# A change to a kernel

A Trainium2 kernel in raw Bass. Each change is traced through the code before it is run; then its result is given, and at the end why.

## The inputs

From the reference program:

~~~python
kernel_name = 'mk_adj_resnorm_d2_adj_r2_55b89d'
~~~

The reference program's inputs, by name, type and shape:

~~~text
x: float32 [8, 1024, 384]
adj: float32 [8, 1024, 1024]
L0_gnn_wq: float32 [384, 384]
L0_gnn_bq: float32 [384]
L0_gnn_wk: float32 [384, 384]
L0_gnn_bk: float32 [384]
L0_gnn_wv: float32 [384, 384]
L0_gnn_bv: float32 [384]
L0_gnn_wo: float32 [384, 384]
L0_gnn_bo: float32 [384]
L0_gnn_w1: float32 [384, 1536]
L0_gnn_b1: float32 [1536]
L0_gnn_w2: float32 [1536, 384]
L0_gnn_b2: float32 [384]
L0_gnn_alpha1: float32 [384]
L0_gnn_gamma1: float32 [384]
L0_gnn_alpha2: float32 [384]
L0_gnn_gamma2: float32 [384]
L1_gnn_Wq: float32 [384, 384]
L1_gnn_bq: float32 [384]
L1_gnn_Wk: float32 [384, 384]
L1_gnn_bk: float32 [384]
L1_gnn_Wv: float32 [384, 384]
L1_gnn_bv: float32 [384]
L1_gnn_beta: float32 []
~~~

## The kernel

This version passes the check below. Parts that the changes do not touch are left out, as marked.

~~~python
from contextlib import ExitStack
import concourse.bass as bass
from concourse import mybir
F32 = mybir.dt.float32
F32R = mybir.dt.float32r
ALU = mybir.AluOpType
ACT = mybir.ActivationFunctionType
P = 128
B, N, D = 8, 1024, 384
FF = 1536
QT = N // P
KT = D // P
CH = 512
NC = N // CH
TPC = CH // P
FT = FF // P
HEADS = (8, 12)
HD = (D // HEADS[0], D // HEADS[1])
GROUP = (2, 4)
VCOL = (64, 32)
RMS_EPS, LN_EPS = 1e-6, 1e-5
MASKED = -9e15
BIG = 3.0e38
STEPS = [QT * h for h in HEADS]
STEP0 = [0, STEPS[0]]
NSTEP = sum(STEPS)
GROUPS = [STEPS[l] // GROUP[l] for l in (0, 1)]
GROUP0 = [0, GROUPS[0]]
NGROUP = sum(GROUPS)
XT_UNITS, QK_UNITS, V_UNITS = KT * NC, KT * 2 * NC, QT
PROJ = XT_UNITS + QK_UNITS + V_UNITS
SPLIT = XT_UNITS + QK_UNITS
TR = 2 * NC * KT
HU = NC * FT
ROOTS = 4 * QT
LN_LAG = 6
def head_pieces(layer, m):
    hd, out, d = HD[layer], [], m * P
    while d < (m + 1) * P:
        n = min(hd - d % hd, (m + 1) * P - d)
        out.append((d - m * P, d // hd, d % hd, n))
        d += n
    return out
def stack_copies(layer, is_k):
    if layer == 0:
        return [(0, 1, 0), (0, 1, 48), (1, 2, 0), (1, 2, 48)] if is_k else [(0, 0, 0), (1, 0, 48)]
    return [(0, 1, 0), (0, 1, 32), (1, 1, 64)] if is_k else [(0, 0, 0), (1, 0, 32), (0, 0, 64)]
def stack_dmas(layer, m, is_k):
    return len(head_pieces(layer, m)) * len(stack_copies(layer, is_k))
def staged(layer, m, is_k):
    n = sum(stack_dmas(0, i, is_k) for i in range(KT)) if layer else 0
    return n + sum(stack_dmas(layer, i, is_k) for i in range(m + 1))
def gnn_kernel(nc, x, adj, wq0, bq0, wk0, bk0, wv0, bv0, wo, bo, w1, b1, w2, b2, al1, ga1, al2, ga2,
               wq1, bq1, wk1, bk1, wv1, bv1, beta, out):
    with ExitStack() as ctx:
        def sb(name, shape, dt=F32, at=ctx):
            return at.enter_context(nc.sbuf_tensor(name, shape, dt))
        def sem(name):
            return ctx.enter_context(nc.semaphore(name))
        def dram(name, shape):
            return nc.dram_tensor(name, shape, F32, kind="Internal").ap()
# ... lines 62 to 65 left out
        X = sb("X", [P, QT, D])
        O = sb("O", [P, QT, D])
        V = sb("V", [P, QT, D])
# ... lines 69 to 74 left out
        betac, powc, epsr, epsl = (small[:, 4 * KT + FT + i:4 * KT + FT + i + 1] for i in range(4))
        ident = sb("ident", [P, P])
        nmax = sb("nmax", [P, QT, HEADS[1]])
        rsum = sb("rsum", [P, QT, HEADS[1]])
        OT = sb("OT", [P, 2, P])
# ... lines 80 to 85 left out
        stg = sb("stg", [P, 2, 2, N], F32R, proj)
        xT = sb("xT", [P, 2, KT, N], F32R, proj)
        wqk = sb("wqk", [P, 4, 2 * KT * P], F32R, proj)
        wv = sb("wv", [P, 2, KT, D], F32R, proj)
        proj.close()
        attn = ExitStack()
        A = sb("A", [P, 3, N], at=attn)
        maskt = sb("maskt", [P, N], at=attn)
        PT = sb("PT", [P, 8, QT, P], at=attn)
        T = sb("T", [P, 3, N], at=attn)
        attn.close()
        ffn = ExitStack()
        hT = sb("hT", [P, 2, 2, CH], F32R, ffn)
        hs = sb("hs", [P, 2, CH], at=ffn)
        sq = sb("sq", [P, D], at=ffn)
        x1T = sb("x1T", [P, NC, 2, KT, CH], F32R, ffn)
# ... lines 102 to 104 left out
        ps = ctx.enter_context(nc.psum_tensor("ps", [P, 8, CH], F32))
        def f32(ap):
            return ap.bitcast(F32)
# ... lines 108 to 118 left out
        wqk_in = [sem(f"wqk_in{i}") for i in range(4)]
        wv_in = sem("wv_in")
        proj_ready = sem("proj_ready")
        proj_hi = sem("proj_hi")
        proj_done = sem("proj_done")
        stg_out = [sem("stg_out_q"), sem("stg_out_k")]
        adj_in = [sem(f"adj_in{i}") for i in range(3)]
        mask_step = sem("mask_step")
        mask_ready = sem("mask_ready")
        scores_ready = sem("scores_ready")
        sum_ready = sem("sum_ready")
        exp_ready = sem("exp_ready")
        pt_ready = sem("pt_ready")
        pt_evacA = sem("pt_evacA")
        pt_evacB = sem("pt_evacB")
        pv_ready = sem("pv_ready")
        ot_evac = sem("ot_evac")
        ob_ready = sem("ob_ready")
        recip_ready = sem("recip_ready")
        norm_done = sem("norm_done")
# ... lines 139 to 168 left out
        def rows(w):
            return w.rearrange("(k p) n -> p k n", p=P)
        PIECES = []
# ... lines 172 to 181 left out
        NP_ = len(PIECES)
        PW = 2 * KT * D
        def split_view(i, part):
            s = arena[:, (i % 3) * PW:(i % 3 + 1) * PW]
            kind = PIECES[i][3]
            if kind == "cols":
                return s.rearrange("p (m h k c) -> p h k m c", m=KT, h=2, k=KT)[:, part]
            if kind == "rows":
                return s.rearrange("p (h k n) -> p h k n", h=2, k=KT)[:, part]
            return s.rearrange("p (f h n) -> p h f n", f=KT, h=2)[:, part]
        def raw_view(i):
            v = raw[:, i % 3, :]
            if PIECES[i][3] == "cols":
                return v.rearrange("p (k m c) -> p k m c", k=KT, m=KT)
            return v.rearrange("p (k n) -> p k n", k=KT)
        def piece_outs(i):
            return len(PIECES[i][2])
        def outs_before(i):
            return sum(piece_outs(j) for j in range(i % 3, i + 1, 3))
        def stack(layer, block, h):
            c = (block * HEADS[layer] + h) * N
            return arena[0:96, c:c + N]
        def v_cols(layer, h):
            return slice(h * HD[layer], (h + 1) * HD[layer])
        def last_of_group(layer, s):
            return s < STEPS[layer] and s % GROUP[layer] == GROUP[layer] - 1
        def wait_alone(eng, sem_, value):
            eng.wait_ge(sem_, value)
            eng.sem_inc(waits_passed, 1)
        def first_weights(sp, l):
            for u in range(4):
                sp.dma_start(f32(wqk[:, u, :]), d_qk[l, u // 2, u % 2]).then_inc(wqk_in[u], 16)
            sp.dma_start(f32(wv[:]).rearrange("p h k n -> p (h k n)"), d_v[l]).then_inc(wv_in, 16)
        def store_and_next(sp, b, t):
            sp.wait_ge(out_ready, b * QT + t + 1)
            sp.dma_start(out[b, t * P:(t + 1) * P, :], O[:, t, :]).then_inc(out_done[t], 16)
            sp.wait_ge(x_free, b * QT + t + 1)
            nb = (b + 1) % B
            sp.dma_start(X[:, t, :], x[nb, t * P:(t + 1) * P, :]).then_inc(x_in[t], 16)
        def rms(link, b, idx, t, gain):
            nc.vector.wait_ge(rms_ready, b * 2 * QT + idx + 1)
            link(nc.vector.scalar_tensor_tensor(out=O[:, t, :], in0=O[:, t, :], scalar=stat[:, t, 2:3], in1=gain,
                                                op0=ALU.mult, op1=ALU.mult))
        def layer_stats(b, src, idx, t):
            nc.vector.bn_stats(stat[:, t, 4:10], src).then_inc(stats_step, 1)
            wait_alone(nc.vector, stats_step, b * 2 * QT + idx + 1)
            nc.vector.bn_aggr(stat[:, t, 10:12], stat[:, t, 4:10]).then_inc(var_ready, 1)
        def layer_norm(b, src, dst, idx, t):
            nc.vector.wait_ge(ln_ready, b * 2 * QT + idx + 1)
            return nc.vector.tensor_scalar(dst, src, stat[:, t, 10:11], stat[:, t, 12:13], ALU.subtract, ALU.mult)
        def inverse_root(pool, b, n, src, eps, dst):
            nc.gpsimd.tensor_tensor(src, src, eps, ALU.add).then_inc(root_step, 1)
            pool.wait_ge(root_step, b * ROOTS + n)
            return nc.gpsimd.tensor_tensor(dst, src, powc, ALU.pow)
        def feed_forward(b, link):
            dve = nc.vector
            def lo_tr(k, hi, lo):
                dve.wait_ge(tr_hi, b * TR + k + 1)
                dve.tensor_tensor(lo, ps[:, 4 + k % 2, :], f32(hi), ALU.subtract).then_inc(tr_lo, 1)
            for c in range(NC):
                for k in range(KT):
                    lo_tr(c * KT + k, oT[:, 0, k, :], oT[:, 1, k, :])
                for j in range(TPC):
                    t = c * TPC + j
                    dve.wait_ge(ao_ready, b * QT + t + 1)
                    dve.tensor_tensor(O[:, t, :], ps[:, 6 + t % 2, 0:D], X[:, t, :], ALU.add).then_inc(ao_read, 1)
                    dve.wait_ge(ao_read, b * QT + t + 1)
                    dve.tensor_tensor(O[:, t, :], O[:, t, :], bo_b, ALU.add).then_inc(res_ready, 1)
                for j in range(TPC):
                    t = c * TPC + j
                    rms(link, b, t, t, al1_b)
                    dve.tensor_tensor(O[:, t, :], O[:, t, :], ga1_b, ALU.add).then_inc(x1_ready, 1)
            for c in range(NC):
                for k in range(KT):
                    lo_tr(NC * KT + c * KT + k, x1T[:, c, 0, k, :], x1T[:, c, 1, k, :])
            def tail_sum(t):
                dve.wait_ge(pre2_ready, b * QT + t + 1)
                dve.wait_ge(y_step, b * HU + (t // TPC + 1) * FT)
                dve.tensor_tensor(O[:, t, :], ps[:, t % TPC, 0:D], O[:, t, :], ALU.add).then_inc(res_ready, 1)
            def tail_norms(t):
                rms(link, b, QT + t, t, al2_b)
                dve.wait_ge(pool_step, b * QT + t + 1)
                link(dve.tensor_tensor(O[:, t, :], O[:, t, :], X[:, t, :], ALU.add))
                layer_stats(b, O[:, t, :], t, t)
            def tail_end(t):
                layer_norm(b, O[:, t, :], X[:, t, :], t, t).then_inc(x_ready, 1)
            for k in range(HU):
                dve.wait_ge(silu_ready, b * HU + k + 1)
                dve.wait_ge(h_hi, b * HU + k + 1)
                dve.tensor_tensor(hT[:, k % 2, 1, :], hs[:, k % 2, :], f32(hT[:, k % 2, 0, :]), ALU.subtract
                                  ).then_inc(h_lo, 1)
                if k == FT:
                    for t in range(TPC):
                        tail_sum(t)
                if k >= FT + 3 and k - FT - 3 < TPC:
                    tail_norms(k - FT - 3)
                if k >= FT + 7 and k - FT - 7 < TPC:
                    tail_end(k - FT - 7)
            for t in range(TPC, QT):
                tail_sum(t)
            for t in range(TPC, QT):
                tail_norms(t)
            for t in range(TPC, QT):
                tail_end(t)
        def out_stats(b, link, t):
            dve = nc.vector
            dve.wait_ge(norm_done, b * NGROUP + GROUP0[1] + (t + 1) * (HEADS[1] // GROUP[1]))
            dve.tensor_tensor(O[:, t, :], O[:, t, :], X[:, t, :], ALU.add).then_inc(x_free, 1)
            dve.wait_ge(x_free, b * QT + t + 1)
            layer_stats(b, O[:, t, :], QT + t, t)
        def transposed_unit(pe, b, k, c, kt):
            if k >= 2:
                pe.wait_ge(tr_lo, b * TR + k - 1)
            for j in range(TPC):
                mm = pe.transpose(ps[:, 4 + k % 2, j * P:(j + 1) * P], O[:, c * TPC + j, kt * P:(kt + 1) * P], ident[:])
            mm.then_inc(tr_ready, 1)
        block = ctx.enter_context(nc.Block())
        @block.sync
        def _(sp):
# ... lines 301 to 316 left out
            with sp.Fori(0, B) as b:
                for l in (0, 1):
                    def load_qk(u):
                        m, is_k = u // 2, u % 2
                        sp.wait_ge(proj_ready, b * 2 * PROJ + l * PROJ + XT_UNITS + NC * (u - 3))
                        sp.dma_start(f32(wqk[:, u % 4, :]), d_qk[l, m, is_k]).then_inc(wqk_in[u % 4], 16)
                    def copy_stacks(u):
                        m, is_k = u // 2, u % 2
                        sp.wait_ge(proj_done, b * 2 * PROJ + l * PROJ + XT_UNITS + NC * (u + 1))
                        for row, h, off, n in head_pieces(l, m):
                            for part, blk, at in stack_copies(l, is_k):
                                dst = arena[at + off:at + off + n, (blk * HEADS[l] + h) * N:(blk * HEADS[l] + h + 1) * N]
                                sp.dma_start(f32(dst), f32(stg[row:row + n, is_k, part, :])).then_inc(stg_out[is_k], 16)
                    if l == 1:
                        sp.wait_ge(ao_ready, b * QT + QT)
                        first_weights(sp, l)
                    for u in range(6):
                        copy_stacks(u)
                        if u + 4 < 6:
                            load_qk(u + 4)
                    for q in range(2):
                        wait_alone(sp, stg_out[q], b * 16 * staged(1, KT - 1, q) + 16 * staged(l, KT - 1, q))
                    for t in range(QT):
                        if t >= 3:
                            sp.wait_ge(sum_ready, b * NSTEP + STEP0[l] + (t - 2) * HEADS[l])
                        sp.dma_start(A[:, t % 3, :], adj[b, t * P:(t + 1) * P, :]).then_inc(adj_in[t % 3], 16)
                        if l == 1 and t >= 3:
                            store_and_next(sp, b, t - 3)
                    if l == 0:
                        sp.wait_ge(scores_ready, b * NSTEP + STEPS[0])
                        for f in range(FT):
                            if f == 1:
                                wait_alone(sp, pt_ready, b * 2 * NSTEP + 2 * STEPS[0])
                                sp.wait_ge(pv_ready, b * NGROUP + GROUPS[0])
                                sp.dma_start(f32(wos[:]).rearrange("p h k n -> p (h k n)"), d_o).then_inc(wo_in, 16)
                            w = 2 * half
                            sp.dma_start(f32(arena[:, f * w:(f + 1) * w]), d_ff[f]).then_inc(ff_in[f], 16)
                    else:
                        wait_alone(sp, pt_ready, b * 2 * NSTEP + 2 * NSTEP)
                        sp.wait_ge(pv_ready, b * NGROUP + NGROUP)
                        first_weights(sp, 0)
                        for t in range(QT - 3, QT):
# ... lines 359 to 367 left out
        def _(pool):
            nc.gpsimd.memset(ident[:], 0.0).then_inc(ident_zero, 1)
            pool.wait_ge(ident_zero, 1)
            nc.gpsimd.affine_select(out=ident[:], in_=ident[:], compare_op=ALU.not_equal, fill=1.0, base=0,
                                    pattern=[[-1, P]], channel_multiplier=1).then_inc(consts_ready, 1)
            nc.gpsimd.memset(powc, -0.5).then_inc(pconst_ready, 1)
            nc.gpsimd.memset(epsr, RMS_EPS).then_inc(pconst_ready, 1)
            nc.gpsimd.memset(epsl, LN_EPS).then_inc(pconst_ready, 1)
            for i, r in enumerate((bo, b2, al1, ga1, al2, ga2)):
                pool.dma_start(rowsc[:, i, :], r.partition_broadcast(P)).then_inc(consts_in, 16)
            for i, r in enumerate((bv0, bv1)):
                pool.dma_start(bvb[:, i, :], r.partition_broadcast(P)).then_inc(consts_in, 16)
            for i, r in enumerate((bq0, bk0, bq1, bk1)):
                pool.dma_start(bqk[:, i // 2, i % 2, :], r.rearrange("(m p) -> p m", p=P),
                               allow_slow_non_contiguous=True).then_inc(bias_in, 16)
            pool.dma_start(b1c, b1.rearrange("(m p) -> p m", p=P), allow_slow_non_contiguous=True).then_inc(bias_in, 16)
            pool.dma_start(betac, beta.partition_broadcast(P)).then_inc(bias_in, 16)
            pool.wait_ge(consts_in, 16 * 8)
            pool.wait_ge(bias_in, 16 * 6)
            pool.wait_ge(pconst_ready, 3)
            with pool.Fori(0, B) as b:
                for t in range(QT):
                    pool.wait_ge(sq_ready, b * 2 * QT + t + 1)
                    inverse_root(pool, b, t + 1, stat[:, t, 0:1], epsr, stat[:, t, 2:3]).then_inc(rms_ready, 1)
                for t in range(QT):
                    pool.wait_ge(x1_ready, b * QT + t + 1)
                    nc.gpsimd.tensor_tensor(X[:, t, :], X[:, t, :], ga2_b, ALU.add).then_inc(pool_step, 1)
                for t in range(QT):
                    pool.wait_ge(tr_ready, b * TR + NC * KT + (t // TPC + 1) * KT)
                    nc.gpsimd.tensor_tensor(O[:, t, :], O[:, t, :], b2_b, ALU.add).then_inc(pre2_ready, 1)
                n = QT
                for c in range(NC):
                    for t in range(c * TPC, (c + 1) * TPC):
                        n += 1
                        pool.wait_ge(sq_ready, b * 2 * QT + QT + t + 1)
                        inverse_root(pool, b, n, stat[:, t, 0:1], epsr, stat[:, t, 2:3]).then_inc(rms_ready, 1)
                    for t in range(c * TPC, (c + 1) * TPC):
                        n += 1
                        pool.wait_ge(var_ready, b * 2 * QT + t + 1)
                        inverse_root(pool, b, n, stat[:, t, 11:12], epsl, stat[:, t, 12:13]).then_inc(ln_ready, 1)
                for t in range(QT + 3):
                    if t >= 3:
                        pool.wait_ge(var_ready, b * 2 * QT + QT + t - 2)
                        inverse_root(pool, b, 3 * QT + t - 2, stat[:, t - 3, 11:12], epsl,
                                     stat[:, t - 3, 12:13]).then_inc(ln_ready, 1)
                    if t >= QT:
                        continue
                    n = t // 3
                    per = [(QT + 2 - i) // 3 for i in range(3)]
                    if t == 0:
                        pool.wait_ge(stg_out[1], b * 16 * staged(1, KT - 1, 1) + 16 * staged(1, KT - 1, 1))
                    else:
                        pool.wait_ge(mask_ready, b * QT + t)
                    wait_alone(pool, adj_in[t % 3], b * 32 * per[t % 3] + 16 * (per[t % 3] + n + 1))
                    nc.gpsimd.tensor_scalar(maskt[:], A[:, t % 3, :], 0.0, MASKED, ALU.is_le, ALU.mult).then_inc(mask_step, 1)
                    wait_alone(pool, mask_step, b * 2 * QT + 2 * t + 1)
                    nc.gpsimd.tensor_scalar(A[:, t % 3, :], A[:, t % 3, :], betac[:, 0:1], None, ALU.mult).then_inc(mask_step, 1)
                    pool.wait_ge(mask_step, b * 2 * QT + 2 * t + 2)
                    nc.gpsimd.tensor_tensor(A[:, t % 3, :], A[:, t % 3, :], maskt[:], ALU.add).then_inc(mask_ready, 1)
        @block.scalar
        def _(act):
            act.wait_ge(bias_in, 16 * 6)
            for l in (0, 1):
                nc.scalar.mul(bqk[:, l, 0, :], bqk[:, l, 0, :], float(HD[l]) ** -0.5).then_inc(w_scaled, 1)
            scaled = 2
            for i in range(NP_):
                act.wait_ge(raw_in[i % 3], 16 * (i // 3 + 1))
                if PIECES[i][1] is not None:
                    nc.scalar.mul(raw[:, i % 3, :], raw[:, i % 3, :], PIECES[i][1]).then_inc(w_scaled, 1)
                    scaled += 1
                    act.wait_ge(w_scaled, scaled)
                if i >= 3:
                    act.wait_ge(split_out[i % 3], 16 * outs_before(i - 3))
                nc.scalar.copy(split_view(i, 0), raw_view(i)).then_inc(w_hi, 1)
            with act.Fori(0, B) as b:
                for l in (0, 1):
                    for u in range(SPLIT):
                        g = l * PROJ + u
                        act.wait_ge(proj_ready, b * 2 * PROJ + g + 1)
                        src = ps[:, g % 8, :]
                        if u < XT_UNITS:
                            k, c = u // NC, u % NC
                            nc.scalar.copy(xT[:, 0, k, c * CH:(c + 1) * CH], src).then_inc(proj_hi, 1)
                        else:
                            v = u - XT_UNITS
                            m, is_k, c = v // (2 * NC), v // NC % 2, v % NC
                            if c == 0 and m > 0:
                                act.wait_ge(stg_out[is_k], b * 16 * staged(1, KT - 1, is_k) + 16 * staged(l, m - 1, is_k))
                            nc.scalar.activation(stg[:, is_k, 0, c * CH:(c + 1) * CH], src, ACT.Identity,
                                                 bias=bqk[:, l, is_k, m:m + 1]).then_inc(proj_hi, 1)
                    n = STEPS[l]
                    for i in range(-2, n + 3):
                        if i >= 2 and last_of_group(l, i - 2):
                            g = (i - 2) // GROUP[l]
                            act.wait_ge(pv_ready, b * NGROUP + GROUP0[l] + g + 1)
                            if g >= 2:
                                act.wait_ge(ob_ready, b * NGROUP + GROUP0[l] + g - 1)
                            nc.scalar.copy(OT[:, g % 2, :], ps[:, 6, 0:P]).then_inc(ot_evac, 1)
                        if 0 <= i < n:
                            act.wait_ge(pt_ready, b * 2 * NSTEP + 2 * (STEP0[l] + i) + 1)
                            if i >= 8:
                                act.wait_ge(pv_ready, b * NGROUP + GROUP0[l] + (i - 8) // GROUP[l] + 1)
                            nc.scalar.copy(PT[:, i % 8, 0:4, :], ps[:, 4, :].rearrange("p (k q) -> p k q", k=4)
                                           ).then_inc(pt_evacA, 1)
                        s = i + 2
                        if s < n:
                            t, h = s // HEADS[l], s % HEADS[l]
                            act.wait_ge(sum_ready, b * NSTEP + STEP0[l] + s + 1)
                            nc.scalar.activation(T[:, s % 3, :], T[:, s % 3, :], ACT.Exp, bias=nmax[:, t, h:h + 1],
                                                 scale=-1.0, accum_out=rsum[:, t, h:h + 1]).then_inc(exp_ready, 1)
                    if l == 0:
                        def hi_tr(k, dst):
                            act.wait_ge(tr_ready, b * TR + k + 1)
                            nc.scalar.copy(dst, ps[:, 4 + k % 2, :]).then_inc(tr_hi, 1)
                        def square(idx, t):
                            act.wait_ge(res_ready, b * 2 * QT + idx + 1)
                            if idx >= 1:
                                act.wait_ge(sq_ready, b * 2 * QT + idx)
                            nc.scalar.activation(sq[:], O[:, t, :], ACT.Square, scale=float(D) ** -0.5,
                                                 accum_out=stat[:, t, 0:1]).then_inc(sq_ready, 1)
                        for c in range(NC):
                            for k in range(KT):
                                if c > 0 and k == 0:
                                    act.wait_ge(ao_ready, b * QT + c * TPC)
                                hi_tr(c * KT + k, oT[:, 0, k, :])
                            for j in range(TPC):
# ... lines 494 to 497 left out
                        for k in range(HU):
                            f = k % FT
                            act.wait_ge(h_ready, b * HU + k + 1)
                            if k >= 2:
                                act.wait_ge(h_lo, b * HU + k - 1)
                            nc.scalar.activation(hs[:, k % 2, :], ps[:, 4 + k % 4, :], ACT.Silu,
                                                 bias=b1c[:, f:f + 1]).then_inc(silu_ready, 1)
                            if k >= 2:
                                act.wait_ge(y_step, b * HU + k - 1)
                            nc.scalar.activation(hT[:, k % 2, 0, :], ps[:, 4 + k % 4, :], ACT.Silu,
                                                 bias=b1c[:, f:f + 1]).then_inc(h_hi, 1)
                            if k >= FT + 2 and k - FT - 2 < TPC:
                                square(QT + k - FT - 2, k - FT - 2)
# ... lines 511 to 513 left out
        def _(dve):
# ... lines 515 to 519 left out
            LINKS = QT * 3
            with dve.Fori(0, B) as b:
                chain = [0]
                def link(ins):
                    chain[0] += 1
                    ins.then_inc(dve_step, 1)
                    dve.wait_ge(dve_step, b * LINKS + chain[0])
                for l in (0, 1):
                    for u in range(PROJ):
# ... lines 529 to 539 left out
                        elif u < SPLIT:
# ... lines 541 to 543 left out
                            nc.vector.scalar_tensor_tensor(
                                out=stg[:, is_k, 1, sl], in0=src, scalar=bqk[:, l, is_k, m:m + 1],
                                in1=f32(stg[:, is_k, 0, sl]), op0=ALU.add, op1=ALU.subtract).then_inc(proj_done, 1)
                        else:
                            t = u - SPLIT
                            nc.vector.tensor_tensor(V[:, t, :], src[:, 0:D], bvb[:, l, :], ALU.add).then_inc(proj_done, 1)
                    n = STEPS[l]
                    G, hd, vc = GROUP[l], HD[l], VCOL[l]
                    for i in range(-2, n + 3 + LN_LAG + 1):
                        e = i - 3 - LN_LAG
                        if l == 1 and e >= 0 and e % HEADS[1] == HEADS[1] - 1 and e < n:
                            t = e // HEADS[1]
                            layer_norm(b, O[:, t, :], O[:, t, :], QT + t, t).then_inc(out_ready, 1)
                        if i >= 3 and last_of_group(l, i - 3):
                            g = (i - 3) // G
                            t, h0 = g * G // HEADS[l], g * G % HEADS[l]
                            dve.wait_ge(recip_ready, b * NGROUP + GROUP0[l] + g + 1)
                            dve.wait_ge(ob_ready, b * NGROUP + GROUP0[l] + g + 1)
                            nc.vector.tensor_tensor(
                                O[:, t, h0 * hd:(h0 + G) * hd].rearrange("p (h d) -> p h d", h=G),
                                ps[:, 7, 0:P].rearrange("p (h d) -> p h d", h=G)[:, :, 0:hd],
                                rsum[:, t, h0:h0 + G].unsqueeze(2).to_broadcast([P, G, hd]),
                                ALU.mult).then_inc(norm_done, 1)
                            if l == 1 and (g + 1) % (HEADS[1] // G) == 0:
                                out_stats(b, link, t)
                        if i >= 2 and last_of_group(l, i - 2):
                            g = (i - 2) // G
                            t, h0 = g * G // HEADS[l], g * G % HEADS[l]
                            dve.wait_ge(exp_ready, b * NSTEP + STEP0[l] + i - 1)
                            nc.vector.reciprocal(rsum[:, t, h0:h0 + G], rsum[:, t, h0:h0 + G]).then_inc(recip_ready, 1)
                        s = i + 2
                        if s < n:
                            t, h = s // HEADS[l], s % HEADS[l]
                            if h == 0:
                                if l == 1:
                                    dve.wait_ge(mask_ready, b * QT + t + 1)
                                else:
                                    per = (QT + 2 - t % 3) // 3
                                    dve.wait_ge(adj_in[t % 3], b * 32 * per + 16 * (t // 3 + 1))
                            if s >= 3:
                                dve.wait_ge(pt_ready, b * 2 * NSTEP + 2 * (STEP0[l] + s - 3) + 2)
                            wait_alone(dve, scores_ready, b * NSTEP + STEP0[l] + s + 1)
                            nc.vector.tensor_tensor_reduce(
                                T[:, s % 3, :].rearrange("p (a n) -> p a n", a=2), ps[:, 2 * (s % 2):2 * (s % 2) + 2, :],
                                A[:, t % 3, :].rearrange("p (a n) -> p a n", a=2), -1.0, BIG, ALU.add, ALU.min,
                                nmax[:, t, h:h + 1]).then_inc(sum_ready, 1)
                        if 0 <= i < n:
                            dve.wait_ge(pt_ready, b * 2 * NSTEP + 2 * (STEP0[l] + i) + 2)
                            if i >= 8:
                                dve.wait_ge(pv_ready, b * NGROUP + GROUP0[l] + (i - 8) // G + 1)
                            nc.vector.tensor_copy(PT[:, i % 8, 4:8, :], ps[:, 5, :].rearrange("p (k q) -> p k q", k=4)
                                                  ).then_inc(pt_evacB, 1)
                    if l == 0:
                        feed_forward(b, link)
                assert chain[0] == LINKS, chain[0]
        @block.tensor
        def _(pe):
            pe.wait_ge(consts_ready, 1)
            def split_product(dst, a_hi, a_lo, b_hi, b_lo, first, last):
                pe.matmul(dst, a_hi, b_hi, start=first, stop=False)
                pe.matmul(dst, a_hi, b_lo, start=False, stop=False)
                return pe.matmul(dst, a_lo, b_hi, start=False, stop=last)
            with pe.Fori(0, B) as b:
                for l in (0, 1):
                    for u in range(PROJ):
# ... lines 609 to 627 left out
                        elif u < SPLIT:
# ... lines 629 to 631 left out
                            if c == 0:
                                per = (2 if i % 4 < 2 else 1)
                                pe.wait_ge(wqk_in[i % 4], b * 32 * per + l * 16 * per + 16 * (i // 4 + 1))
                            if v == 0:
                                pe.wait_ge(proj_done, b * 2 * PROJ + l * PROJ + XT_UNITS)
# ... lines 637 to 641 left out
                        else:
# ... lines 643 to 646 left out
                            for k in range(KT):
                                mm = split_product(bank[:, 0:D], xT[:, 0, k, sl], xT[:, 1, k, sl], wv[:, 0, k, :], wv[:, 1, k, :],
                                                   k == 0, k == KT - 1)
                        mm.then_inc(proj_ready, 1)
                    n, G, vc = STEPS[l], GROUP[l], VCOL[l]
                    for q in range(2):
                        pe.wait_ge(stg_out[q], b * 16 * staged(1, KT - 1, q) + 16 * staged(l, KT - 1, q))
                    pe.wait_ge(proj_done, b * 2 * PROJ + (l + 1) * PROJ)
                    for i in range(-2, n + 3):
                        s = i + 2
                        if s < n:
                            t, h = s // HEADS[l], s % HEADS[l]
                            if s >= 2:
                                pe.wait_ge(sum_ready, b * NSTEP + STEP0[l] + s - 1)
                            q_s = stack(l, 0, h)[:, t * P:(t + 1) * P]
                            for c in range(NC):
                                dst, sl = ps[:, 2 * (s % 2) + c, :], slice(c * CH, (c + 1) * CH)
                                mm = pe.matmul(dst, q_s, stack(l, 1, h)[:, sl], start=True, stop=(l == 1))
                                if l == 0:
                                    mm = pe.matmul(dst, q_s, stack(l, 2, h)[:, sl], start=False, stop=True)
                            mm.then_inc(scores_ready, 1)
                        if 0 <= i < n:
                            pe.wait_ge(exp_ready, b * NSTEP + STEP0[l] + i + 1)
                            for part, evac in ((0, pt_evacA), (1, pt_evacB)):
                                if i >= 1:
                                    pe.wait_ge(evac, b * NSTEP + STEP0[l] + i)
                                for k in range(4):
                                    kk = part * 4 + k
                                    mm = pe.transpose(ps[:, 4 + part, k * P:(k + 1) * P],
                                                      T[:, i % 3, kk * P:(kk + 1) * P], ident[:])
                                mm.then_inc(pt_ready, 1)
                        if i >= 2 and last_of_group(l, i - 2):
                            g = (i - 2) // G
                            pe.wait_ge(ot_evac, b * NGROUP + GROUP0[l] + g + 1)
                            if g >= 1:
                                pe.wait_ge(norm_done, b * NGROUP + GROUP0[l] + g)
                            pe.transpose(ps[:, 7, 0:P], OT[:, g % 2, :], ident[:]).then_inc(ob_ready, 1)
                        if i >= 1 and last_of_group(l, i - 1):
                            g = (i - 1) // G
                            pe.wait_ge(pt_evacA, b * NSTEP + STEP0[l] + i)
                            pe.wait_ge(pt_evacB, b * NSTEP + STEP0[l] + i)
                            if g >= 1:
                                pe.wait_ge(ot_evac, b * NGROUP + GROUP0[l] + g)
                            for k in range(QT):
                                for j in range(G):
                                    s2 = g * G + j
                                    mm = pe.matmul(ps[j * vc:j * vc + HD[l], 6, 0:P], V[:, k, v_cols(l, s2 % HEADS[l])],
                                                   PT[:, s2 % 8, k, :], start=(k == 0), stop=(k == QT - 1))
                            mm.then_inc(pv_ready, 1)
                    if l == 0:
                        pe.wait_ge(norm_done, b * NGROUP + GROUPS[0])
                        for c in range(NC):
                            for k in range(KT):
                                transposed_unit(pe, b, c * KT + k, c, k)
                            if c == 0:
                                pe.wait_ge(wo_in, b * 16 + 16)
                            pe.wait_ge(tr_lo, b * TR + (c + 1) * KT)
                            for j in range(TPC):
# ... lines 705 to 708 left out
                                for k in range(KT):
                                    mm = split_product(ps[:, 6 + t % 2, 0:D], oT[:, 0, k, sl], oT[:, 1, k, sl],
                                                       wos[:, 0, k, :], wos[:, 1, k, :], k == 0, k == KT - 1)
                                mm.then_inc(ao_ready, 1)
                        for c in range(NC):
                            pe.wait_ge(x1_ready, b * QT + (c + 1) * TPC)
                            for k in range(KT):
                                transposed_unit(pe, b, NC * KT + c * KT + k, c, k)
                        def hidden(k):
# ... lines 718 to 728 left out
                            for kk in range(KT):
                                mm = split_product(ps[:, 4 + k % 4, :], w[:, 0, kk, :], w[:, 1, kk, :],
                                                   x1T[:, c, 0, kk, :], x1T[:, c, 1, kk, :], kk == 0, kk == KT - 1)
                            mm.then_inc(h_ready, 1)
                        def result(k):
                            c, f = k // FT, k % FT
                            pe.wait_ge(h_lo, b * HU + k + 1)
                            w = arena[:, f * 2 * half + half:(f + 1) * 2 * half].rearrange("p (h n) -> p h n", h=2)
                            for j in range(TPC):
                                if c > 0 and f == 0:
                                    pe.wait_ge(res_ready, b * 2 * QT + QT + (c - 1) * TPC + j + 1)
                                sl = slice(j * P, (j + 1) * P)
                                mm = split_product(ps[:, j, 0:D], hT[:, k % 2, 0, sl], hT[:, k % 2, 1, sl],
                                                   w[:, 0, :], w[:, 1, :], f == 0, f == FT - 1)
                            mm.then_inc(y_step, 1)
                        hidden(0)
                        hidden(1)
# ... lines 746 to 751 left out
_INS = ['x', 'adj'] + ['L0_gnn_' + n for n in _L0] + ['L1_gnn_' + n for n in _L1]
def kernel(**inputs):
# ... lines 754 to 759 left out
    for name in _INS:
# ... lines 761 to 764 left out
        args.append(nc.dram_tensor(f"in_{name}", a.shape, _mybir.dt.from_np(a.dtype), kind="ExternalInput").ap())
    o = nc.dram_tensor("out_0", (B, N, D), _mybir.dt.float32, kind="ExternalOutput").ap()
# ... lines 767 to 770 left out
~~~

## The check

Each version is built for the chip and then run in the instruction-level simulator with its race detector on. The run must end, and the outputs must be finite and agree with the reference within bounds. A version can fail by a data race, a semaphore race, a deadlock, NaN or inf, wrong values, a read of memory that it has not written, or a refusal by the build. The simulator fills memory that was never written with NaN and refuses most reads of bytes that still belong to an earlier tile.

## Change 1, to the kernel above

~~~diff
--- before.py
+++ after.py
@@ -33,6 +33,11 @@
 TR = 2 * NC * KT
 HU = NC * FT
 ROOTS = 4 * QT
+AHEAD = 3
+TS = AHEAD + 1
+PTS = 8
+AS = 2
+ADJ_USES = QT // AS
 LN_LAG = 6
 def head_pieces(layer, m):
     hd, out, d = HD[layer], [], m * P
@@ -89,10 +94,10 @@
         wv = sb("wv", [P, 2, KT, D], F32R, proj)
         proj.close()
         attn = ExitStack()
-        A = sb("A", [P, 3, N], at=attn)
+        A = sb("A", [P, AS, N], at=attn)
         maskt = sb("maskt", [P, N], at=attn)
-        PT = sb("PT", [P, 8, QT, P], at=attn)
-        T = sb("T", [P, 3, N], at=attn)
+        PT = sb("PT", [P, PTS, QT, P], at=attn)
+        T = sb("T", [P, TS, N], at=attn)
         attn.close()
         ffn = ExitStack()
         hT = sb("hT", [P, 2, 2, CH], F32R, ffn)
@@ -122,7 +127,7 @@
         proj_hi = sem("proj_hi")
         proj_done = sem("proj_done")
         stg_out = [sem("stg_out_q"), sem("stg_out_k")]
-        adj_in = [sem(f"adj_in{i}") for i in range(3)]
+        adj_in = [sem(f"adj_in{i}") for i in range(AS)]
         mask_step = sem("mask_step")
         mask_ready = sem("mask_ready")
         scores_ready = sem("scores_ready")
@@ -337,9 +342,9 @@
                     for q in range(2):
                         wait_alone(sp, stg_out[q], b * 16 * staged(1, KT - 1, q) + 16 * staged(l, KT - 1, q))
                     for t in range(QT):
-                        if t >= 3:
-                            sp.wait_ge(sum_ready, b * NSTEP + STEP0[l] + (t - 2) * HEADS[l])
-                        sp.dma_start(A[:, t % 3, :], adj[b, t * P:(t + 1) * P, :]).then_inc(adj_in[t % 3], 16)
+                        if t >= AS:
+                            sp.wait_ge(sum_ready, b * NSTEP + STEP0[l] + (t - AS + 1) * HEADS[l])
+                        sp.dma_start(A[:, t % AS, :], adj[b, t * P:(t + 1) * P, :]).then_inc(adj_in[t % AS], 16)
                         if l == 1 and t >= 3:
                             store_and_next(sp, b, t - 3)
                     if l == 0:
@@ -412,18 +417,16 @@
                                      stat[:, t - 3, 12:13]).then_inc(ln_ready, 1)
                     if t >= QT:
                         continue
-                    n = t // 3
-                    per = [(QT + 2 - i) // 3 for i in range(3)]
                     if t == 0:
                         pool.wait_ge(stg_out[1], b * 16 * staged(1, KT - 1, 1) + 16 * staged(1, KT - 1, 1))
                     else:
                         pool.wait_ge(mask_ready, b * QT + t)
-                    wait_alone(pool, adj_in[t % 3], b * 32 * per[t % 3] + 16 * (per[t % 3] + n + 1))
-                    nc.gpsimd.tensor_scalar(maskt[:], A[:, t % 3, :], 0.0, MASKED, ALU.is_le, ALU.mult).then_inc(mask_step, 1)
+                    wait_alone(pool, adj_in[t % AS], b * 32 * ADJ_USES + 16 * (ADJ_USES + t // AS + 1))
+                    nc.gpsimd.tensor_scalar(maskt[:], A[:, t % AS, :], 0.0, MASKED, ALU.is_le, ALU.mult).then_inc(mask_step, 1)
                     wait_alone(pool, mask_step, b * 2 * QT + 2 * t + 1)
-                    nc.gpsimd.tensor_scalar(A[:, t % 3, :], A[:, t % 3, :], betac[:, 0:1], None, ALU.mult).then_inc(mask_step, 1)
+                    nc.gpsimd.tensor_scalar(A[:, t % AS, :], A[:, t % AS, :], betac[:, 0:1], None, ALU.mult).then_inc(mask_step, 1)
                     pool.wait_ge(mask_step, b * 2 * QT + 2 * t + 2)
-                    nc.gpsimd.tensor_tensor(A[:, t % 3, :], A[:, t % 3, :], maskt[:], ALU.add).then_inc(mask_ready, 1)
+                    nc.gpsimd.tensor_tensor(A[:, t % AS, :], A[:, t % AS, :], maskt[:], ALU.add).then_inc(mask_ready, 1)
         @block.scalar
         def _(act):
             act.wait_ge(bias_in, 16 * 6)
@@ -456,24 +459,24 @@
                             nc.scalar.activation(stg[:, is_k, 0, c * CH:(c + 1) * CH], src, ACT.Identity,
                                                  bias=bqk[:, l, is_k, m:m + 1]).then_inc(proj_hi, 1)
                     n = STEPS[l]
-                    for i in range(-2, n + 3):
-                        if i >= 2 and last_of_group(l, i - 2):
-                            g = (i - 2) // GROUP[l]
+                    for i in range(-2, n + GROUP[l] + 2):
+                        if i > GROUP[l] and last_of_group(l, i - GROUP[l] - 1):
+                            g = (i - GROUP[l] - 1) // GROUP[l]
                             act.wait_ge(pv_ready, b * NGROUP + GROUP0[l] + g + 1)
                             if g >= 2:
                                 act.wait_ge(ob_ready, b * NGROUP + GROUP0[l] + g - 1)
-                            nc.scalar.copy(OT[:, g % 2, :], ps[:, 6, 0:P]).then_inc(ot_evac, 1)
+                            nc.scalar.copy(OT[:, g % 2, :], ps[:, 6, g % 2 * P:(g % 2 + 1) * P]).then_inc(ot_evac, 1)
                         if 0 <= i < n:
                             act.wait_ge(pt_ready, b * 2 * NSTEP + 2 * (STEP0[l] + i) + 1)
-                            if i >= 8:
-                                act.wait_ge(pv_ready, b * NGROUP + GROUP0[l] + (i - 8) // GROUP[l] + 1)
-                            nc.scalar.copy(PT[:, i % 8, 0:4, :], ps[:, 4, :].rearrange("p (k q) -> p k q", k=4)
+                            if i >= PTS:
+                                act.wait_ge(pv_ready, b * NGROUP + GROUP0[l] + (i - PTS) // GROUP[l] + 1)
+                            nc.scalar.copy(PT[:, i % PTS, 0:4, :], ps[:, 4, :].rearrange("p (k q) -> p k q", k=4)
                                            ).then_inc(pt_evacA, 1)
                         s = i + 2
                         if s < n:
                             t, h = s // HEADS[l], s % HEADS[l]
                             act.wait_ge(sum_ready, b * NSTEP + STEP0[l] + s + 1)
-                            nc.scalar.activation(T[:, s % 3, :], T[:, s % 3, :], ACT.Exp, bias=nmax[:, t, h:h + 1],
+                            nc.scalar.activation(T[:, s % TS, :], T[:, s % TS, :], ACT.Exp, bias=nmax[:, t, h:h + 1],
                                                  scale=-1.0, accum_out=rsum[:, t, h:h + 1]).then_inc(exp_ready, 1)
                     if l == 0:
                         def hi_tr(k, dst):
@@ -549,19 +552,19 @@
                             nc.vector.tensor_tensor(V[:, t, :], src[:, 0:D], bvb[:, l, :], ALU.add).then_inc(proj_done, 1)
                     n = STEPS[l]
                     G, hd, vc = GROUP[l], HD[l], VCOL[l]
-                    for i in range(-2, n + 3 + LN_LAG + 1):
-                        e = i - 3 - LN_LAG
+                    for i in range(-AHEAD, n + G + 2 + LN_LAG + 1):
+                        e = i - G - 2 - LN_LAG
                         if l == 1 and e >= 0 and e % HEADS[1] == HEADS[1] - 1 and e < n:
                             t = e // HEADS[1]
                             layer_norm(b, O[:, t, :], O[:, t, :], QT + t, t).then_inc(out_ready, 1)
-                        if i >= 3 and last_of_group(l, i - 3):
-                            g = (i - 3) // G
+                        if i >= G + 2 and last_of_group(l, i - G - 2):
+                            g = (i - G - 2) // G
                             t, h0 = g * G // HEADS[l], g * G % HEADS[l]
                             dve.wait_ge(recip_ready, b * NGROUP + GROUP0[l] + g + 1)
                             dve.wait_ge(ob_ready, b * NGROUP + GROUP0[l] + g + 1)
                             nc.vector.tensor_tensor(
                                 O[:, t, h0 * hd:(h0 + G) * hd].rearrange("p (h d) -> p h d", h=G),
-                                ps[:, 7, 0:P].rearrange("p (h d) -> p h d", h=G)[:, :, 0:hd],
+                                ps[:, 7, g % 2 * P:(g % 2 + 1) * P].rearrange("p (h d) -> p h d", h=G)[:, :, 0:hd],
                                 rsum[:, t, h0:h0 + G].unsqueeze(2).to_broadcast([P, G, hd]),
                                 ALU.mult).then_inc(norm_done, 1)
                             if l == 1 and (g + 1) % (HEADS[1] // G) == 0:
@@ -571,27 +574,26 @@
                             t, h0 = g * G // HEADS[l], g * G % HEADS[l]
                             dve.wait_ge(exp_ready, b * NSTEP + STEP0[l] + i - 1)
                             nc.vector.reciprocal(rsum[:, t, h0:h0 + G], rsum[:, t, h0:h0 + G]).then_inc(recip_ready, 1)
-                        s = i + 2
+                        s = i + AHEAD
                         if s < n:
                             t, h = s // HEADS[l], s % HEADS[l]
                             if h == 0:
                                 if l == 1:
                                     dve.wait_ge(mask_ready, b * QT + t + 1)
                                 else:
-                                    per = (QT + 2 - t % 3) // 3
-                                    dve.wait_ge(adj_in[t % 3], b * 32 * per + 16 * (t // 3 + 1))
-                            if s >= 3:
-                                dve.wait_ge(pt_ready, b * 2 * NSTEP + 2 * (STEP0[l] + s - 3) + 2)
+                                    dve.wait_ge(adj_in[t % AS], b * 32 * ADJ_USES + 16 * (t // AS + 1))
+                            if s >= TS:
+                                dve.wait_ge(pt_ready, b * 2 * NSTEP + 2 * (STEP0[l] + s - TS) + 2)
                             wait_alone(dve, scores_ready, b * NSTEP + STEP0[l] + s + 1)
                             nc.vector.tensor_tensor_reduce(
-                                T[:, s % 3, :].rearrange("p (a n) -> p a n", a=2), ps[:, 2 * (s % 2):2 * (s % 2) + 2, :],
-                                A[:, t % 3, :].rearrange("p (a n) -> p a n", a=2), -1.0, BIG, ALU.add, ALU.min,
+                                T[:, s % TS, :].rearrange("p (a n) -> p a n", a=2), ps[:, 2 * (s % 2):2 * (s % 2) + 2, :],
+                                A[:, t % AS, :].rearrange("p (a n) -> p a n", a=2), -1.0, BIG, ALU.add, ALU.min,
                                 nmax[:, t, h:h + 1]).then_inc(sum_ready, 1)
                         if 0 <= i < n:
                             dve.wait_ge(pt_ready, b * 2 * NSTEP + 2 * (STEP0[l] + i) + 2)
-                            if i >= 8:
-                                dve.wait_ge(pv_ready, b * NGROUP + GROUP0[l] + (i - 8) // G + 1)
-                            nc.vector.tensor_copy(PT[:, i % 8, 4:8, :], ps[:, 5, :].rearrange("p (k q) -> p k q", k=4)
+                            if i >= PTS:
+                                dve.wait_ge(pv_ready, b * NGROUP + GROUP0[l] + (i - PTS) // G + 1)
+                            nc.vector.tensor_copy(PT[:, i % PTS, 4:8, :], ps[:, 5, :].rearrange("p (k q) -> p k q", k=4)
                                                   ).then_inc(pt_evacB, 1)
                     if l == 0:
                         feed_forward(b, link)
@@ -652,8 +654,8 @@
                     for q in range(2):
                         pe.wait_ge(stg_out[q], b * 16 * staged(1, KT - 1, q) + 16 * staged(l, KT - 1, q))
                     pe.wait_ge(proj_done, b * 2 * PROJ + (l + 1) * PROJ)
-                    for i in range(-2, n + 3):
-                        s = i + 2
+                    for i in range(-AHEAD, n + G + 2):
+                        s = i + AHEAD
                         if s < n:
                             t, h = s // HEADS[l], s % HEADS[l]
                             if s >= 2:
@@ -673,26 +675,29 @@
                                 for k in range(4):
                                     kk = part * 4 + k
                                     mm = pe.transpose(ps[:, 4 + part, k * P:(k + 1) * P],
-                                                      T[:, i % 3, kk * P:(kk + 1) * P], ident[:])
+                                                      T[:, i % TS, kk * P:(kk + 1) * P], ident[:])
                                 mm.then_inc(pt_ready, 1)
-                        if i >= 2 and last_of_group(l, i - 2):
-                            g = (i - 2) // G
+                        if i > G and last_of_group(l, i - G - 1):
+                            g = (i - G - 1) // G
                             pe.wait_ge(ot_evac, b * NGROUP + GROUP0[l] + g + 1)
-                            if g >= 1:
-                                pe.wait_ge(norm_done, b * NGROUP + GROUP0[l] + g)
-                            pe.transpose(ps[:, 7, 0:P], OT[:, g % 2, :], ident[:]).then_inc(ob_ready, 1)
-                        if i >= 1 and last_of_group(l, i - 1):
-                            g = (i - 1) // G
-                            pe.wait_ge(pt_evacA, b * NSTEP + STEP0[l] + i)
-                            pe.wait_ge(pt_evacB, b * NSTEP + STEP0[l] + i)
-                            if g >= 1:
-                                pe.wait_ge(ot_evac, b * NGROUP + GROUP0[l] + g)
-                            for k in range(QT):
+                            if g >= 2:
+                                pe.wait_ge(norm_done, b * NGROUP + GROUP0[l] + g - 1)
+                            pe.transpose(ps[:, 7, g % 2 * P:(g % 2 + 1) * P], OT[:, g % 2, :], ident[:]).then_inc(ob_ready, 1)
+                        if G <= i < n + G:
+                            g, part = i // G - 1, i % G
+                            if part == 0:
+                                pe.wait_ge(pt_evacA, b * NSTEP + STEP0[l] + i)
+                                pe.wait_ge(pt_evacB, b * NSTEP + STEP0[l] + i)
+                                if g >= 2:
+                                    pe.wait_ge(ot_evac, b * NGROUP + GROUP0[l] + g - 1)
+                            for k in range(part * QT // G, (part + 1) * QT // G):
                                 for j in range(G):
                                     s2 = g * G + j
-                                    mm = pe.matmul(ps[j * vc:j * vc + HD[l], 6, 0:P], V[:, k, v_cols(l, s2 % HEADS[l])],
-                                                   PT[:, s2 % 8, k, :], start=(k == 0), stop=(k == QT - 1))
-                            mm.then_inc(pv_ready, 1)
+                                    mm = pe.matmul(ps[j * vc:j * vc + HD[l], 6, g % 2 * P:(g % 2 + 1) * P],
+                                                   V[:, k, v_cols(l, s2 % HEADS[l])],
+                                                   PT[:, s2 % PTS, k, :], start=(k == 0), stop=(k == QT - 1))
+                            if part == G - 1:
+                                mm.then_inc(pv_ready, 1)
                     if l == 0:
                         pe.wait_ge(norm_done, b * NGROUP + GROUPS[0])
                         for c in range(NC):
~~~

### Trace

1. Hunks in order.
- Constants: AHEAD=3, TS=4, PTS=8, AS=2, ADJ_USES=4.
- SBUF: A goes from 3 to 2 slots, T from 3 to 4, PT stays at 8.
- adj_in: two semaphores.
- SP: the adj load uses slot t%2 and waits on sum_ready from t=2; store_and_next(t-3) stays where it was.
- Pool: mask steps on A[t%2], new adj_in count.
- ACT: the OT copy moves to i = last step + G + 1 and reads bank 6, columns g%2*128; Exp on T[s%4], still s=i+2.
- DVE: the norm moves to last step + G + 2 and reads bank 7, columns g%2*128; layer_norm at e=i-G-2-6; reduce at s=i+3.
- PE: scores at s=i+3; the back transpose goes to a half of bank 7 and waits norm_done g-1; PV is spread over G trips into a half of bank 6 and waits ot_evac g-1.

2. Space and legality. A loses 4096 B per partition and T gains 4096 B, so the total is unchanged. T then starts 4096 B lower. All PSUM slices are fp32 inside columns 0:256 of one bank, on ACT, DVE and PE.

3. adj_in counts. Each semaphore gets 4 loads per layer, 128 per batch = 32*4. Layer 0, t=0: DVE waits 16; t=7: 16*(3+1)=64 on adj_in1. Layer 1, t=0: Pool waits 16*(4+0+1)=80; t=7: 128. Can two loads be in flight on one semaphore? Load t waits `sum_ready` for (t-1)*HEADS, which is every reduce of tile t-2, and those followed the wait on load t-2. That same wait also frees the slot A[t%2].

4. Layer 0 (G=2, n=64), PE by trips. Group g is multiplied at i=2g+2 (k 0..3) and i=2g+3 (k 4..7, then `pv_ready`). The back transpose for g comes at i with i-3 = 2g+1, so i=2g+4. ACT copies OT(g) at its trip 2g+4, and DVE norms g at its trip 2g+5. Last group g=31: PV at i=64,65, transpose at 66, norm at 67; the ranges end at 67 (PE, ACT) and 74 (DVE). Counts of pv_ready, ot_evac, ob_ready and norm_done stay at 32.

5. Does a cycle form in layer 0? PE trip 4: scores s=7 wait sum_ready 6 (DVE trip 2). The transposes wait exp_ready 5 (ACT trip 2) and evac 4 (trip 3 of ACT and DVE). The back transpose waits ot_evac 1, the first instruction of ACT trip 4, which needs pv_ready 1 from PE trip 3. DVE trip 5 needs ob_ready 1 from PE trip 4. DVE's reduce at trip i waits pt_ready of step s-4 = i-1, from PE trip i-1. ACT trip i's Exp s=i+2 needs DVE trip i-1. Every wait points backwards. Load t=2 needs sum_ready 8 (DVE trip 4), and DVE needs it at s=16 (trip 13).

6. T and PT slots. The reduce into T[s%4] waits for both transposes of step s-4 by `2*(s-TS)+2`. PT[i%8] is rewritten after `pv_ready` (i-8)//G+1. In layer 1 at i=8 that is group 0, finished at PE trip 7, before ACT trip 8 needs it. PV part 0 waits pt_evac ≥ i, covering steps up to i-1, the last of group g.

7. Bank 6. Is ACT's read of OT(g) ordered against PE's writes for g+1? In PE trip 4 the program order is: `pe.wait_ge(ot_evac, ... g + 1)` for g=0, the back transpose, then PV part 0 of group 1. So group 1's first write follows the completed copy of group 0, although the explicit wait only asks for g-1. ACT's copy of group 1 waits pv_ready 2, after the last matmul of group 1. Layer 1 is alike: transpose of g at i=4g+8, PV(g+1) part 0 at i=4g+8, later in the trip. No overlap on bank 6. `start=(k==0)` clears bits only in the quadrants each j writes (64-partition or 32-partition offsets), and no other matmul touches bank 6 between the parts.

8. Bank 7, layer 0. PE writes `ps[:, 7, g%2*P:...]` after norm_done ≥ g-1, which only covers group g-2. DVE reads group g-1's half at its trip 2g+3, and PE writes group g's half at trip 2g+4. The Trainium skill, PSUM — Partial Sum Buffer, states that disjoint columns of one bank and quadrant still collide, so another edge is needed. In PE trip 2g+4 the PT transposes come first with `pe.wait_ge(evac, ... + i)` on pt_evacB ≥ 2g+4. That is DVE's copy of step 2g+3, the last instruction of DVE trip 2g+3. The norm of g-1 is issued earlier in that trip on the same queue, which the same page calls strict FIFO. For g=1: PE trip 6 waits pt_evacB 6, from DVE trip 5, which holds norm 0. Closed for i < n, resting on same-engine order.

9. The tail of layer 0. The evac waits sit under `0 <= i < n`. Group 30's transpose is at i=64=n. The transposes are skipped, and the part 0 wait on pt_evacB 64 comes after the back transpose in that trip. Before it PE knows pt_evacB ≥ 63 (trip 63 transposes; DVE trip 62) and norm_done ≥ 29 (group 28). Norm 29 is at DVE trip 63 and reads bank 7 columns 128:256. PE writes columns 0:128 at trip 64. Another chain? PE waits ot_evac 31: ACT trip 64, after pv_ready 31 and ob_ready 29, all PE events. ACT's Exp waits reach sum_ready 64, the reduce s=63 at DVE trip 60. Nothing reaches DVE trip 63. PE's scores ended at trip 60. So the transpose of group 30 and the norm of group 29 are unordered on bank 7, all quadrants.

10. Group 31 at i=66 waits norm_done ≥ 30 (group 29). Norm 30 at DVE trip 65 reads columns 0:128 once ob_ready 31 arrives. PE meanwhile runs PV(31), waits ot_evac 32, and writes columns 128:256. PE's last DVE knowledge is pt_evacB 64 (trip 63). A second unordered pair on bank 7. The old `norm_done ... + g` wait had closed both.

11. Layer 1 waits. SP after load t=3 runs store_and_next(0) and waits out_ready 1. That comes at e=11, DVE trip 23, after ln_ready 9. Pool gives it at t=3, after mask t=2. Mask 2 needs load 2, which waits sum_ready 12 (s=11, DVE trip 8); var_ready comes from out_stats at trip 17. Load 3 needs s=23 (trip 20), and mask 3 is needed at trip 33. Load 4 needs s=35 (trip 32). Pool's root for tile 1 at t=4 comes after mask 3 and before mask 4, and is needed at trip 35. Load 5 follows out_ready 2 (trip 35). No cycle. The bank 7 tail in layer 1 has the same shape: group 23 at i=100 against norm 22 at trip 97.

12. Weighing. Counts, slots and space hold and no deadlock appears. The one fault is the PE write against the DVE read of bank 7 in different column halves at the end of layer 0 of batch 0 (groups 30/29, then 31/30). It lacks an ordering edge on every schedule. The data would be right in a byte-level model, so the result turns on the detector counting a bank conflict. The forecast is a data race on PSUM bank 7.

Verdict before the run: it fails with a data race (chance of passing: 22 in 100).

### Result

The version failed with a data race.

~~~text
PsumBankConflict: PSUM bank conflict (core 0): PE WRITE(ps) and the earlier DVE READ(ps) both use PSUM bank 7, partitions 0-31, and nothing orders them: the earlier instruction is DVE instruction #292 and engine PE is only synchronized with DVE instructions through #291.
Prior Instruction I-4360 : DVE TensorTensor wait:S[ob_ready]>=R[DVE_tmp_4356] out=[dt.float32@O_set+2784:[[3072, 128], [1, 96]]] in=[dt.float32@ps_set+3712:[[4096, 128], [64, 2], [1, 48]], dt.float32@rsum_set+86:[[96, 128], [1, 2], [0, 48]]] op=AluOpType.mult  update:S[norm_done]++1
Current Instruction I-8391 :  PE Matmult wait:S[norm_done]>=R[PE_tmp_8302] out=[dt.float32@ps_set+3584:[[4096, 128], [1, 128]]] in=[dt.float32@ident_set:[[128, 128], [1, 128]], dt.float32@OT_set:[[256, 128], [1, 128]]] start_tensor_calc=True stop_tensor_calc=True is_transpose=True tile_size=(128, 128) tile_position=(0, 0)  update:S[ob_ready]++1
~~~

## Trying a fix

Step 9 found this. The message's DVE TensorTensor reads `ps_set+3712`, with `O_set+2784` and `rsum_set+86` giving tile 7, head 2: norm 29. The PE Matmult writes `ps_set+3584`: group 30. The repair must make each back transpose wait for norm g-1, covering step 10 and layer 1 too.

~~~diff
--- before.py
+++ after.py
@@ -681,6 +681,6 @@
                             g = (i - G - 1) // G
                             pe.wait_ge(ot_evac, b * NGROUP + GROUP0[l] + g + 1)
-                            if g >= 2:
-                                pe.wait_ge(norm_done, b * NGROUP + GROUP0[l] + g - 1)
+                            if g >= 1:
+                                pe.wait_ge(norm_done, b * NGROUP + GROUP0[l] + g)
                             pe.transpose(ps[:, 7, g % 2 * P:(g % 2 + 1) * P], OT[:, g % 2, :], ident[:]).then_inc(ob_ready, 1)
                         if G <= i < n + G:
~~~

A count of g covers norm g-1, so each write to bank 7 follows the last read of it, in both layers and tails. The new risk is a cycle. Norm g-1 needs only `ob_ready` g and comes at DVE trip 2g+3 in layer 0 or 4g+5 in layer 1, before PE trips 2g+4 and 4g+8. Bank 6 already has step 7's order. No count or space changes. A fault hidden behind this one, in layer 1 or left-out lines, remains possible. Chance of passing: 90 in 100.

The patched version passed the check.

The pass confirms that `norm_done ... + g` closes the reported pair without a deadlock; the patched version was not run on a chip. It cures the fault. The only overlap of a back transpose with the previous norm that it rules out is the one in the tails, which is the fault itself: for i < n the `pt_evacB` wait of step 8 already ordered the two. By the same reading, a wait limited to trips i ≥ n would also serve; it was not run. Not "each" transpose waits: group 0 is guarded by `proj_done`. Norm g-1 does not need "only `ob_ready` g": it also waits `recip_ready`, which DVE raises earlier itself.

## Why change 1 failed

The deciding rule is in the Trainium skill, PSUM — Partial Sum Buffer: two engines must be kept apart per bank and quadrant, even on disjoint columns. When the two overlap in time, a chip raises `PSUM_COLLISION` and the read can return wrong data (not run). Before the change, `norm_done ... + g` under `g >= 1` ordered every later back transpose in the loop after the previous group's read.

The trace in hindsight. Step 9 decided it, and it holds. Step 12 forecasts the right failure, but it places "the one fault" only at the end of layer 0 of batch 0. That is too narrow: layer 1 has the pair of step 11, and the tails recur in every batch. The result settles step 12's doubt: the detector counts a conflict between disjoint columns of one bank. It also supports step 8, since no earlier group was reported and synchronization is counted along DVE's instruction order. The pairs in step 10 (31/30) and step 11 (23/22) follow from the code but were not reported separately. The patched version orders both by the same wait.

To carry over. When a change double-buffers inside one PSUM bank by columns and loosens a wait by one group, check that the PE write is still ordered against the other half's reader. Do it on the loop's tail trips too, where guarded blocks that carried an incidental wait are skipped.
